# A change to a kernel

A Trainium2 kernel in raw Bass. Each change is traced through the code before it is run; then its result is given, and at the end why.

## The inputs

From the reference program:

~~~python
kernel_name = 'mk_sandwich_d2_jaxref_r8_893c63'
~~~

The reference program's inputs, by name, type and shape:

~~~text
L0_attn_x: float32 [4, 512, 256]
L0_attn_A_log: float32 [256, 16]
L0_attn_D: float32 [256]
L0_attn_W_xproj: float32 [96, 256]
L0_attn_W_dt: float32 [256, 64]
L0_attn_b_dt: float32 [256]
L0_ffn_gamma: float32 [256]
L0_ffn_beta: float32 [256]
L0_ffn_weight: float32 [256, 256]
L0_ffn_bias: float32 [256]
L0_ffn_alpha: float32 [256]
L1_attn_W_delta: float32 [256, 128]
L1_attn_W_dt: float32 [128, 256]
L1_attn_b_dt: float32 [256]
L1_attn_W_B: float32 [256, 16]
L1_attn_W_C: float32 [256, 16]
L1_attn_A_log: float32 [256, 16]
L1_attn_D: float32 [256]
L1_ffn_gate_w: float32 [16, 256]
L1_ffn_w1: float32 [16, 176, 256]
L1_ffn_w2: float32 [16, 256, 176]
L1_ffn_w3: float32 [16, 176, 256]
L1_ffn_sw1: float32 [352, 256]
L1_ffn_sw2: float32 [256, 352]
L1_ffn_sw3: float32 [352, 256]
~~~

## The kernel

This version passes the check below. Parts that the changes do not touch are left out, as marked.

~~~python
import concourse.bass as bass
from concourse import mybir
from contextlib import ExitStack
F32 = mybir.dt.float32
BF16 = mybir.dt.bfloat16
U32 = mybir.dt.uint32
ALU = mybir.AluOpType
ACT = mybir.ActivationFunctionType
AX = mybir.AxisListType
P = 128
D = 256
H = D // P
BATCH, SEQ = 4, 512
T = BATCH * SEQ
C = T // P
CQ = 4
Q = C // CQ
N = 16
RANK = (64, 128)
E = 16
ES = 18
INTER = 176
IR = INTER - P
EPS = 1e-5
UNITS = N * H
STATE_RING, ABAR_RING, CREP_RING = 8, 2, 4
TILES = 2 * T // P + E - 1
LOADS = 4
AHEAD = 2
SHARED_FIRST = 10
REP = 2
def sandwich_kernel(nc, x, eye, spread, a_log, d_skip, w_in, w_dt, b_dt, gamma, beta, weight, bias, alpha,
                    gate_wt, upper, counts, w13, w2, x_sorted, y_sorted, out):
    ctx = ExitStack()
    with ctx:
        def sb(name, shape, dt=F32):
            return ctx.enter_context(nc.sbuf_tensor(name, shape, dt))
        def sem(name):
            return ctx.enter_context(nc.semaphore(name))
        X = sb("residual", [P, C, D])
# ... lines 41 to 85 left out
        cut = [0]
        def part(*shape):
            size = 1
            for n in shape:
                size *= n
            view = route[:, cut[0]:cut[0] + size]
            cut[0] += size
            return view.rearrange("p (a b) -> p a b", a=shape[0])
# ... lines 94 to 124 left out
        bank = [ctx.enter_context(nc.psum_tensor(f"bank{i}", [P, 512], F32)) for i in range(8)]
# ... lines 126 to 135 left out
        var_ready, std_ready = sem("var_ready"), sem("std_ready")
        scale_ready = {name: sem(f"scale_ready_{name}") for name in ("x_norm", "y_add", "f_norm", "r_add", "m_norm")}
        norm_ready = sem("norm_ready")
        tr_ready, tr_copied = sem("tr_ready"), sem("tr_copied")
# ... lines 140 to 173 left out
        out_ready = sem("out_ready")
        into_ssm = ["x_stat", "x_norm", "turn", "proj", "pre", "err"]
        softplus = ["log", "dt"]
        out_of_ssm = ["y_turn", "y_stat", "y_add"]
        routing = ["x_stat", "x_norm", "turn", "gate", "softmax", "pick"]
        combine = [("gates", 3), ("m_add", 0), ("gates", 5), ("m_add", 1), ("gates", C - SHARED_FIRST),
                   ("m_stat", 0), ("m_stat", 1), ("m_add", 2), ("m_norm", 0), ("m_stat", 2), ("m_norm", 1), ("m_add", 3), ("m_out", 0), ("m_stat", 3), ("m_norm", 2), ("m_out", 1), ("m_norm", 3), ("m_out", 2), ("m_out", 3)]
        ffn = ["f_stat", "g_stat", "f_norm", "f_turn", "f_mm", "f_back", "r_stat", "r_add"]
        normaliser = {"x_norm": "DVE", "y_add": "ACT", "f_norm": "ACT", "r_add": "ACT", "m_norm": "ACT"}
        def norm_of(name, l):
            return {"x_norm": (tok_a, X, norm_ready), "f_norm": (tok_a, X, g_normed),
                    "y_add": (f_tok[l - 1], f_tok[l - 1], y_normed), "r_add": (f_tok[0], f_tok[0], r_normed),
                    "m_norm": (f_moe, f_moe, m_normed)}[name]
        block = ctx.enter_context(nc.Block())
        def normalise_by(engine, name, q, l):
            dst, src, signal = norm_of(name, l)
            for c in range(q * CQ, (q + 1) * CQ):
                ins = engine.tensor_scalar(dst[:, c, :], src[:, c, :], mom[:, c, 0:1], rstd[:, c:c + 1], ALU.subtract, ALU.mult)
                ins.then_inc(signal, 1)
# ... lines 193 to 225 left out
            def tile_load(at, i):
                if i >= LOADS:
                    sp.wait_ge(xt_ready, at(i - LOADS + 1))
                sp.dma_start(tile_x[:, i % LOADS, :], x_tiles[at.slice(i)].rearrange("t p d -> (t p) d"))\
                  .then_inc(x_loaded[i % LOADS], 16)
            def tile_store(at, i):
                sp.wait_ge(ty_copied, at(i + 1))
                sp.dma_start(y_tiles[at.slice(i)].rearrange("t p d -> (t p) d"), tile_y[:, i % LOADS, :])\
                  .then_inc(y_stored[i % LOADS], 16)
# ... lines 235 to 252 left out
        def _(dve):
# ... lines 254 to 256 left out
            def done(ins, times=1):
                steps[0] += times
                return ins.then_inc(dve_done, 1)
            def settle():
                dve.wait_ge(dve_done, steps[0])
            def stat(src, q, ready=None, count=0, each=1):
                for c in range(q * CQ, (q + 1) * CQ):
                    j = c - q * CQ
                    if ready is not None and j % each == 0:
                        dve.wait_ge(ready, count + j // each + 1)
                    done(dve.bn_stats(st6[:, c, :], src[:, c, :]))
                settle()
                for c in range(q * CQ, (q + 1) * CQ):
                    ins = dve.bn_aggr(mom[:, c, :], st6[:, c, :])
                ins.then_inc(var_ready, 1)
                norms[0] += 1
                stat_of[q] = norms[0]
            def scale(name, q, l):
                g = slice(q * CQ, (q + 1) * CQ)
                dve.wait_ge(std_ready, stat_of[q])
                if name == "f_norm":
                    done(dve.reciprocal(std[:, g], std[:, g]))
                    settle()
# ... lines 280 to 292 left out
            def stage(name, q, l):
                g = slice(q * CQ, (q + 1) * CQ)
                t = slice(q * SEQ, (q + 1) * SEQ)
                k = l * Q + q
                if name == "x_stat":
                    if l == 0:
                        dve.wait_ge(ld_x[q], 16)
# ... lines 300 to 302 left out
                    else:
                        stat(X, q, y_added, (Q + q) * CQ)
                elif name == "x_norm":
                    if l:
                        dve.wait_ge(ytr_copied, l * Q * H)
                    scale(name, q, l)
                elif name == "proj":
                    dve.wait_ge(bc_high, k + 1)
                    dve.tensor_tensor(state[:, q, :], bank[1][:, :], bcT[:, t], ALU.subtract).then_inc(bc_rest, 1)
                elif name == "pre":
                    dve.wait_ge(bc_mid, k + 1)
                    dve.tensor_tensor(bcT[96:P, t], state[96:P, q, :], bcT[96:P, t], ALU.subtract).then_inc(bc_ready, 1)
                elif name == "err":
                    for h in range(H):
                        i = k * H + h + 1
# ... lines 318 to 324 left out
                    for h in range(H):
                        dve.wait_ge(err_ready, k * H + h + 1)
                        done(dve.tensor_tensor(dtT[:, h, t], dtT[:, h, t], uT[:, h, t], ALU.subtract))
                elif name == "dt":
                    settle()
                    for h in range(H):
                        dve.wait_ge(ln_ready, k * H + h + 1)
                        dve.tensor_tensor(dtT[:, h, t], dtT[:, h, t], w_buf[:, h, t], ALU.add).then_inc(dt_ready, 1)
                    for h in range(H - 1):
                        dve.wait_ge(dt_ready, k * H + h + 1)
                        done(dve.tensor_tensor(uT[:, h, t], dtT[:, h, t], feat_a[:, h, t], ALU.mult))
                elif name == "y_stat":
                    stat(f_tok[l - 1], q, ytr_copied, ((l - 1) * Q + q) * 2, 2)
                elif name == "y_add":
                    scale(name, q, l)
                elif name == "f_stat":
                    stat(X, q, y_added, q * CQ)
                elif name == "g_stat":
                    dve.wait_ge(std_ready, stat_of[q])
                    done(dve.reciprocal(rstd[:, g], std[:, g]))
# ... lines 345 to 349 left out
                    stat_of[q] = norms[0]
                elif name == "f_norm":
                    scale(name, q, l)
                elif name == "f_mm":
                    for h in range(H):
                        dve.wait_ge(ffn_ready, q * H + h + 1)
                        dve.tensor_scalar(feat_a[:, h, t], bank[4 + h][:, :], bias_sb[:, h:h + 1], alpha_sb[:, h:h + 1],
                                          ALU.add, ALU.mult).then_inc(scaled, 1)
                elif name == "r_stat":
                    stat(f_tok[0], q, ftok_copied, q * 2, 2)
                elif name == "r_add":
                    scale(name, q, l)
                elif name == "softmax":
                    dve.wait_ge(gate_ready, q + 1)
                    done(dve.tensor_reduce(row[:, g], logits[q], AX.X, ALU.max))
                    settle()
                    dve.tensor_tensor(probs[:, g, :], logits[q], row[:, g].unsqueeze(2).to_broadcast([P, CQ, E]),
                                      ALU.subtract).then_inc(sm_in, 1)
                elif name == "pick":
                    dve.wait_ge(sm_out, q + 1)
                    done(dve.tensor_reduce(row[:, g], probs[:, g, :], AX.X, ALU.add))
# ... lines 371 to 391 left out
            def ssm_weights(l):
                dve.wait_ge(ld_ssm[l], 80)
                dve.wait_ge(a_exp_ready, l + 1)
                dve.tensor_scalar(a_sb[l][:, :, :], a_sb[l][:, :, :], -1.0, None, ALU.mult).then_inc(a_ready, 1)
                for h in range(H):
                    ins = dve.tensor_scalar(ddiag[:, h, :], ident[:, :], dskip_sb[l][:, h:h + 1], None, ALU.mult)
                ins.then_inc(ddiag_ready, 1)
# ... lines 399 to 449 left out
            def shared_gates(n):
                for i in range(shared_done[0], shared_done[0] + n):
                    dve.wait_ge(silu_ready, i + 1)
                    dve.tensor_tensor(gated[:, i % 2, :], silu[:, i % 2, :], bank[i % 2][:, INTER:2 * INTER],
                                      ALU.mult).then_inc(gated_ready, 1)
                shared_done[0] += n
# ... lines 456 to 491 left out
            def tile_in(at, i):
                dve.wait_ge(xt_ready, at(i + 1))
                dve.tensor_copy(tile_xT[:, i % 2].rearrange("p h t -> p (h t)"), work[i % 2][:, 0:D]).then_inc(xt_copied, 1)
            def tile_gate(at, i):
                dve.wait_ge(tsilu_ready, at(i + 1))
                dve.tensor_tensor(gated[:, i % 2, :], silu[:, i % 2, :], bank[i % 2][:, INTER:2 * INTER],
                                  ALU.mult).then_inc(tgated_ready, 1)
            def tile_out(at, i):
                if i >= LOADS:
                    dve.wait_ge(y_stored[i % LOADS], at.stored(i))
                dve.wait_ge(ty_ready, at(i + 1))
                dve.tensor_copy(tile_y[:, i % LOADS, :], ysum[i % 2][:, 0:D]).then_inc(ty_copied, 1)
            def tile_step(at, i):
                if i >= 0:
                    tile_gate(at, i)
                if i + 2 < TILES:
                    tile_in(at, i + 2)
                if i >= 1:
                    tile_out(at, i - 1)
# ... lines 511 to 533 left out
        def _(act):
            roots, norms = [0], dict.fromkeys(scale_ready, 0)
            def root(q):
                g = slice(q * CQ, (q + 1) * CQ)
                roots[0] += 1
                act.wait_ge(var_ready, roots[0])
                act.activation(std[:, g], mom[:, g, 1], ACT.Sqrt, bias=eps_sb[:, 0:1]).then_inc(std_ready, 1)
            def normalise(name, q, l):
                norms[name] += 1
                act.wait_ge(scale_ready[name], norms[name])
                dst, src, signal = norm_of(name, l)
                for c in range(q * CQ, (q + 1) * CQ):
                    act.activation(dst[:, c, :], src[:, c, :], ACT.Identity, scale=rstd[:, c:c + 1], bias=shift[:, c:c + 1])\
                       .then_inc(signal, 1)
            def stage(name, q, l):
                g = slice(q * CQ, (q + 1) * CQ)
                t = slice(q * SEQ, (q + 1) * SEQ)
                k = l * Q + q
                if name in ("x_stat", "y_stat", "f_stat", "g_stat", "r_stat", "m_stat"):
                    root(q)
                elif name in norms:
                    if normaliser[name] == "ACT":
                        normalise(name, q, l)
                elif name == "turn":
                    for h in range(H):
                        act.wait_ge(tr_ready, k * H + h + 1)
                        act.activation(feat_a[:, h, t], work[h][:, :], ACT.Copy).then_inc(tr_copied, 1)
                elif name == "proj":
                    act.wait_ge(proj_ready, 2 * k + 1)
                    act.activation(dtpT[0:RANK[l], t], bank[0][0:RANK[l], :], ACT.Copy).then_inc(proj_copied, 1)
                    act.wait_ge(proj_ready, 2 * k + 2)
                    act.activation(bcT[:, t], bank[1][:, :], ACT.Copy).then_inc(bc_high, 1)
                elif name == "pre":
                    act.wait_ge(bc_rest, k + 1)
                    act.activation(bcT[64:P, t], state[64:P, q, :], ACT.Copy).then_inc(bc_mid, 1)
# ... lines 569 to 573 left out
                    for h in range(H):
                        act.wait_ge(pre_used, k * H + h + 1)
                        act.activation(uT[:, h, t], uT[:, h, t], ACT.Exp, scale=-1.0).then_inc(exp_ready, 1)
                elif name == "log":
                    for h in range(H):
                        act.wait_ge(err_ready, k * H + h + 1)
                        act.activation(w_buf[:, h, t], w_buf[:, h, t], ACT.Ln).then_inc(ln_ready, 1)
                elif name == "y_turn":
                    for j in range(2):
                        act.wait_ge(ytr_ready, ((l - 1) * Q + q) * 2 + j + 1)
                        act.activation(f_tok[l - 1][:, q * CQ + 2 * j:q * CQ + 2 * j + 2, :],
                                       bank[j][:, :].rearrange("p (c d) -> p c d", c=2), ACT.Copy).then_inc(ytr_copied, 1)
                elif name == "f_turn":
                    if q == 0:
                        act.wait_ge(fsign_in, 2)
# ... lines 589 to 593 left out
                    for h in range(H):
                        act.wait_ge(ftr_ready, q * H + h + 1)
                        act.activation(a_signT[:, h, t], bank[2 + h][:, :], ACT.Sign, scale=gamma_sb[:, h:h + 1],
                                       bias=beta_sb[:, h:h + 1]).then_inc(ftr_copied, 1)
                elif name == "softmax":
                    act.wait_ge(sm_in, q + 1)
                    act.activation(probs[:, g, :], probs[:, g, :], ACT.Exp).then_inc(sm_out, 1)
                elif name == "f_back":
                    for j in range(2):
                        act.wait_ge(ftok_ready, q * 2 + j + 1)
# ... lines 604 to 610 left out
                def state_n(b, n, first):
                    if n >= CREP_RING or (n < AHEAD and not first):
                        act.wait_ge(hc_ready, b * UNITS + (base + H * (n - CREP_RING + 1)))
                    act.wait_ge(crep_ready, b * N + (nbase + n + 1))
                    for h in range(H):
                        u = n * H + h
                        part = slice(h * SEQ // H, (h + 1) * SEQ // H)
                        if not (first and u < ABAR_RING):
                            act.wait_ge(h_ready, b * UNITS + (base + u + 1 - ABAR_RING))
                        act.activation(crep[:, n % CREP_RING, part], cps[n % REP][:, part], ACT.Copy).then_inc(crep_copied, 1)
                        act.activation(abar[u % ABAR_RING][:, :], dtT[:, h, bass.ds(b * SEQ, SEQ)], ACT.Exp,
                                       scale=a_sb[l][:, h, n:n + 1]).then_inc(abar_ready, 1)
                def sequence(b, last):
                    for n in range(AHEAD, N):
                        state_n(b, n, False)
                    if not last:
                        for n in range(AHEAD):
                            state_n(b + 1, n, False)
                    act.wait_ge(state_free, b * UNITS + (base + UNITS + STATE_RING))
                    act.nop()
                    for h in range(H):
                        act.activation(yT[:, h, bass.ds(b * SEQ, SEQ)], ysum[h][:, :], ACT.Copy).then_inc(ysum_free, 1)
# ... lines 633 to 650 left out
            def shared(lo, hi):
                for i in range(2 * lo, 2 * hi + 2):
                    if i < 2 * hi:
                        act.wait_ge(up_ready, i + 1)
                        act.activation(silu[:, i % 2, :], bank[i % 2][:, 0:INTER], ACT.Silu).then_inc(silu_ready, 1)
                    if 2 * lo <= i - 1 < 2 * hi:
                        act.wait_ge(gT_ready, i)
                        turned_out((i - 1) % 2).then_inc(gT_copied, 1)
                    c = (i - 2) // 2
                    if i % 2 and c >= lo:
                        act.wait_ge(moe_ready, c + 1)
                        act.activation(f_moe[:, c, :], ysum[c % 2][:, 0:D], ACT.Copy).then_inc(moe_copied, 1)
            def turned_out(k):
                act.activation(gatedT[:, k, 0, :], bank[2 + k][:, 0:P], ACT.Copy)
                return act.activation(gatedT[0:IR, k, 1, :], bank[2 + k][0:IR, P:2 * P], ACT.Copy)
            def tile_step(at, i):
                if 0 <= i + 1 < TILES:
                    act.wait_ge(tup_ready, at(i + 2))
                    act.activation(silu[:, (i + 1) % 2, :], bank[(i + 1) % 2][:, 0:INTER], ACT.Silu).then_inc(tsilu_ready, 1)
                if i >= 0:
                    act.wait_ge(tgT_ready, at(i + 1))
                    turned_out(i % 2).then_inc(tgT_copied, 1)
# ... lines 673 to 678 left out
        def _(pool):
# ... lines 680 to 683 left out
            def product(l):
                base = l * BATCH * UNITS
                with pool.Fori(0, BATCH) as b:
                    for u in range(UNITS):
                        n, h = u // H, u % H
                        if h == 0:
                            pool.wait_ge(crep_copied, b * UNITS + (base + H * (n + 1)))
                        pool.wait_ge(h_ready, b * UNITS + (base + u + 1))
                        s = state[:, u % STATE_RING, :]
                        pool.tensor_tensor(s, s, crep[:, n % CREP_RING, :], ALU.mult).then_inc(hc_ready, 1)
            norms = dict.fromkeys(scale_ready, 0)
            def stage(name, q, l):
                g = slice(q * CQ, (q + 1) * CQ)
                if name in norms and normaliser[name] == "Pool":
                    norms[name] += 1
                    pool.wait_ge(scale_ready[name], norms[name])
                    normalise_by(pool, name, q, l)
                if name in ("y_add", "r_add"):
                    f, f_normed, x_added = (f_tok[l - 1], y_normed, y_added) if name == "y_add" else (f_tok[0], r_normed, r_added)
                    for c in range(q * CQ, (q + 1) * CQ):
                        n = ((l - 1) * C if name == "y_add" else 0) + c + 1
                        pool.wait_ge(f_normed, n)
                        pool.tensor_tensor(X[:, c, :], X[:, c, :], f[:, c, :], ALU.add).then_inc(x_added, 1)
                elif name == "dt":
                    k = l * Q + q
                    t = slice(q * SEQ, (q + 1) * SEQ)
# ... lines 710 to 726 left out
            for k in range(LOADS):
                pool.wait_ge(y_stored[k], 16 * len(range(k, TILES, LOADS)))
            for q in range(Q):
                for k in range(2):
# ... lines 731 to 735 left out
        def _(pe):
            def stage(name, q, l):
                t = slice(q * SEQ, (q + 1) * SEQ)
                k = l * Q + q
                if name == "turn":
                    pe.wait_ge(norm_ready, (k + 1) * CQ)
                    if k:
                        pe.wait_ge(tr_copied, k * H)
                    for h in range(H):
# ... lines 745 to 747 left out
                        ins.then_inc(tr_ready, 1)
                elif name == "proj":
                    r = RANK[l]
                    if q == 0:
                        pe.wait_ge(ld_ssm[l], 80)
                        pe.wait_ge(bcw_ready, l + 1)
                        if l:
                            pe.wait_ge(ftok_copied, Q * 2)
                    if k:
                        pe.wait_ge(proj_copied, k)
                        pe.wait_ge(bc_rest, k)
                    pe.wait_ge(tr_copied, (k + 1) * H)
                    for h in range(H):
                        ins = pe.matmul(bank[0][0:r, :], win_sb[l][:, h, 0:r], feat_a[:, h, t], start=h == 0, stop=h == H - 1)
                    ins.then_inc(proj_ready, 1)
                    for h in range(H):
                        ins = pe.matmul(bank[1][:, :], bcw_sb[l][:, h].rearrange("p k j -> p (k j)"), feat_a[:, h, t],
                                        start=h == 0, stop=h == H - 1)
                    ins.then_inc(proj_ready, 1)
                elif name == "pre":
                    pe.wait_ge(proj_copied, k + 1)
                    if l and q == 0:
                        pe.wait_ge(ftr_copied, Q * H)
                    if k:
                        pe.wait_ge(pre_used, k * H)
                    for h in range(H):
                        pe.matmul(bank[2 + h][:, :], wdt_sb[l][:, h * P:(h + 1) * P], dtpT[0:RANK[l], t],
                                  start=True, stop=True).then_inc(pre_ready, 1)
                elif name == "gate":
                    if q == 0:
                        pe.wait_ge(ld_gate, 48)
                    pe.wait_ge(tr_copied, (k + 1) * H)
                    for j in range(CQ):
                        c = q * CQ + j
                        for h in range(H):
                            ins = pe.matmul(logits[q][:, j, :], feat_a[:, h, c * P:(c + 1) * P], gatew_sb[:, h, :],
                                            start=h == 0, stop=h == H - 1)
                    ins.then_inc(gate_ready, 1)
                elif name == "y_turn":
                    pe.wait_ge(ysum_free, H + ((l - 1) * BATCH + q + 1) * H)
                    if q:
                        pe.wait_ge(ytr_copied, ((l - 1) * Q + q) * H)
                    for j in range(2):
                        for i in range(2):
                            c = q * CQ + 2 * j + i
                            for h in range(H):
                                ins = pe.transpose(bank[j][:, (i * H + h) * P:(i * H + h + 1) * P],
                                                   yT[:, h, c * P:(c + 1) * P], ident[:, :])
                        ins.then_inc(ytr_ready, 1)
                elif name == "f_turn":
                    if q == 0:
                        pe.wait_ge(fsign_out, 1)
                        for i in range(H):
                            for h in range(H):
                                o = bank[4][:, 0:D].bitcast(BF16)[:, i * D + h * P:i * D + (h + 1) * P]
                                ins = pe.transpose(o, fw_sign[:, h, i * P:(i + 1) * P], ident_bf[:, :])
                        ins.then_inc(fwT_ready, 1)
                    pe.wait_ge(g_normed, (q + 1) * CQ)
                    if q:
                        pe.wait_ge(ftr_copied, q * H)
                    for h in range(H):
                        for j in range(CQ):
                            ins = pe.transpose(bank[2 + h][:, j * P:(j + 1) * P], tok_a[:, q * CQ + j, h * P:(h + 1) * P],
                                               ident[:, :])
                        ins.then_inc(ftr_ready, 1)
                elif name == "f_mm":
                    if q == 0:
                        pe.wait_ge(fwT_copied, 1)
                    else:
                        pe.wait_ge(scaled, q * H)
                    pe.wait_ge(ftr_copied, (q + 1) * H)
                    for i in range(H):
                        for h in range(H):
                            ins = pe.matmul(bank[4 + i][:, :], fw_signT[:, h, i * P:(i + 1) * P], a_signT[:, h, t],
                                            start=h == 0, stop=h == H - 1)
                        ins.then_inc(ffn_ready, 1)
                elif name == "f_back":
                    pe.wait_ge(scaled, (q + 1) * H)
                    pe.wait_ge(ytr_copied if q == 0 else ftok_copied, Q * 2 if q == 0 else q * 2)
                    for j in range(2):
                        for i in range(2):
                            c = q * CQ + 2 * j + i
                            for h in range(H):
                                ins = pe.transpose(bank[j][:, (i * H + h) * P:(i * H + h + 1) * P],
                                                   feat_a[:, h, c * P:(c + 1) * P], ident[:, :])
                        ins.then_inc(ftok_ready, 1)
            def scan(l):
                base, nbase = l * BATCH * UNITS, l * BATCH * N
                pe.wait_ge(bc_ready, (l + 1) * BATCH)
                pe.wait_ge(ddiag_ready, l + 1)
                pe.wait_ge(pre_used, (l + 1) * BATCH * H)
                def replicate(b, n, first=False):
                    rhs = bcT[:, bass.ds(b * SEQ, SEQ)]
                    if not first:
                        pe.wait_ge(b_ready, b * UNITS + (base + H * (n + 1 - REP)))
                    pe.matmul(brep[n % REP][:, :], spread_bf[:, n:n + 1].to_broadcast([P, P]), rhs,
                              start=True, stop=True).then_inc(brep_ready, 1)
                    if not first:
                        pe.wait_ge(crep_copied, b * UNITS + (base + H * (n + 1 - REP)))
                    pe.matmul(cps[n % REP][:, :], spread_bf[:, N + n:N + n + 1].to_broadcast([P, P]), rhs,
                              start=True, stop=True).then_inc(crep_ready, 1)
                def sequence(b, last):
                    for n in range(N):
                        if n + REP < N:
                            replicate(b, n + REP)
                        elif not last:
                            replicate(b + 1, n + REP - N)
                        for h in range(H):
                            u = n * H + h
                            if n == 0:
                                pe.wait_ge(ysum_free, b * H + (l * BATCH * H + h + 1))
                            pe.wait_ge(hc_ready, b * UNITS + (base + u + 1))
                            pe.matmul(ysum[h][:, :], ident[:, :], state[:, u % STATE_RING, :], start=n == 0,
                                      stop=n == N - 1).then_inc(state_free, 1)
                        if N // 2 <= n < N // 2 + H:
                            h = n - N // 2
                            pe.matmul(ysum[h][:, :], ddiag[:, h, :], feat_a[:, h, bass.ds(b * SEQ, SEQ)], start=False, stop=False)
                for n in range(REP):
                    replicate(0, n, True)
                with pe.Fori(0, BATCH - 1) as b:
                    sequence(b, False)
                sequence(BATCH - 1, True)
            pe.sem_inc(state_free, STATE_RING)
            pe.sem_inc(ysum_free, H)
            pe.wait_ge(ld_ident, 16)
            for name, q in [*in_turn(into_ssm), *in_turn(softplus)]:
                stage(name, q, 0)
            scan(0)
            for name, q in [*in_turn(out_of_ssm + ffn + into_ssm), *in_turn(softplus)]:
                stage(name, q, 1)
            scan(1)
            for name, q in in_turn(out_of_ssm + routing):
                stage(name, q, 2)
            def up(xT, e, k):
                for h in range(H):
                    ins = pe.matmul(bank[k][:, 0:2 * INTER], xT[h], w13_sb[:, h, e, :], start=h == 0, stop=h == H - 1)
                return ins
            def turn(k):
                pe.transpose(bank[2 + k][:, 0:P], gated[:, k, 0:P], ident[:, :])
                return pe.transpose(bank[2 + k][0:IR, P:2 * P], gated[:, k, P:INTER], ident[:, :])
            def down(o, e, k, first, last):
                pe.matmul(ysum[o][:, 0:D], gatedT[:, k, 0, :], w2a[:, e, :], start=first, stop=False)
                return pe.matmul(ysum[o][:, 0:D], gatedT[0:IR, k, 1, :], w2b[:, e, :], start=False, stop=last)
            def expert_rows():
                pe.wait_ge(onehot_ready, Q)
                flat = picked.rearrange("p c e -> p (c e)")
                pe.matmul(work[0][:, 0:C * E], upper_sb[:, :], flat, start=True, stop=True)
                pe.matmul(work[1][:, 0:C * E], ones[:, :], flat, start=True, stop=True).then_inc(prefix_ready, 1)
            def shared(lo, hi):
                for i in range(2 * lo, 2 * hi + 2):
                    if i < 2 * hi:
                        if i >= 2:
                            pe.wait_ge(gated_ready, i - 1)
                        c = i // 2
                        up([feat_a[:, h, c * P:(c + 1) * P] for h in range(H)], E + i % 2, i % 2).then_inc(up_ready, 1)
                    if i == 1:
                        expert_rows()
                    if 2 * lo <= i - 1 < 2 * hi:
                        pe.wait_ge(gated_ready, i)
                        turn((i - 1) % 2).then_inc(gT_ready, 1)
                    if i - 2 >= 2 * lo:
                        j = i - 2
                        c = j // 2
                        pe.wait_ge(gT_copied, j + 1)
                        if j % 2 == 0 and c >= 2:
                            pe.wait_ge(moe_copied, c - 1)
                        ins = down(c % 2, E + j % 2, j % 2, j % 2 == 0, j % 2 == 1)
                        if j % 2:
                            ins.then_inc(moe_ready, 1)
            expert_reg = [pe.alloc_register(f"expert{k}") for k in range(LOADS)]
            def expert(i):
                return pe.snap(expert_reg[i % LOADS], min_val=0, max_val=E - 1)
            def tile_step(at, i):
                if 0 <= i + 1 < TILES:
                    pe.reg_load(expert_reg[(i + 1) % LOADS], tile_e[0:1, at.slice(i + 1)])
                if i + 2 < TILES:
                    j = i + 2
                    pe.wait_ge(x_loaded[j % LOADS], at.loaded(j))
                    for h in range(H):
                        if h and i >= 3:
                            pe.wait_ge(ty_copied, at(i - 2))
                        ins = pe.transpose(work[j % 2][:, h * P:(h + 1) * P], tile_x[:, j % LOADS, h * P:(h + 1) * P], ident[:, :])
                    ins.then_inc(xt_ready, 1)
                if 0 <= i + 1 < TILES:
                    pe.wait_ge(xt_copied, at(i + 2))
                    up([tile_xT[:, (i + 1) % 2, h, :] for h in range(H)], bass.ds(expert(i + 1), 1), (i + 1) % 2).then_inc(tup_ready, 1)
                if i >= 0:
                    pe.wait_ge(tgated_ready, at(i + 1))
                    turn(i % 2).then_inc(tgT_ready, 1)
                if i >= 1:
                    tile_down(at, i - 1)
            def tile_down(at, i):
                if i >= TILES - 3:
                    pe.wait_ge(ty_copied, i - 1)
                pe.wait_ge(tgT_copied, at(i + 1))
                down(i % 2, bass.ds(expert(i), 1), i % 2, True, True).then_inc(ty_ready, 1)
            pe.wait_ge(ld_w13, 16 * H)
            pe.wait_ge(ld_w2, 32)
            shared(0, SHARED_FIRST)
            pe.wait_ge(moe_copied, SHARED_FIRST)
            pe.wait_ge(experts_ready, 1)
            run_tiles(pe, tile_step)
            tile_down(Tile(), TILES - 1)
            pe.wait_ge(ty_copied, TILES)
            shared(SHARED_FIRST, C)
def in_turn(stages):
    for step in range(len(stages) + Q - 1):
        for q in range(Q):
            if 0 <= step - q < len(stages):
                yield stages[step - q], q
class Tile:
    def __init__(self, m=None):
        self.m = m
    def __call__(self, i):
        return i if self.m is None else self.m * LOADS + i
    def loaded(self, i):
        n = 16 * (i // LOADS + 1)
        return n if self.m is None else self.m * 16 + n
    def stored(self, i):
        n = 16 * (i // LOADS)
        return n if self.m is None else self.m * 16 + n
    def slice(self, i):
        return slice(i, i + 1) if self.m is None else bass.ds(self.m * LOADS + i, 1)
def run_tiles(engine, step):
    first = LOADS + 2
    rounds = (TILES - 2 - first) // LOADS
    for i in range(-2, first):
        step(Tile(), i)
    with engine.Fori(0, rounds) as m:
        for k in range(LOADS):
            step(Tile(m), first + k)
    for i in range(first + rounds * LOADS, TILES):
        step(Tile(), i)
def kernel(**inputs):
    import numpy as np
    import concourse.bacc as bacc
    from concourse import mybir as mb
    from concourse.bass_utils import run_bass_kernel_spmd as launch
    i = {k: np.asarray(v) for k, v in inputs.items()}
    sw1, sw3 = (i[f"L1_ffn_{n}"].reshape(ES - E, INTER, D) for n in ("sw1", "sw3"))
    sw2 = i["L1_ffn_sw2"].reshape(D, ES - E, INTER).transpose(1, 0, 2)
    w1, w3, w2 = (np.concatenate([i[f"L1_ffn_{n}"], s]) for n, s in (("w1", sw1), ("w3", sw3), ("w2", sw2)))
    arrays = {
        "x": i["L0_attn_x"].reshape(T, D),
        "eye": np.eye(P, dtype=np.float32),
        "spread": np.concatenate([np.eye(2 * N), 0 * np.eye(2 * N), np.eye(2 * N), np.eye(2 * N)]).astype(np.float32),
        "a_log0": i["L0_attn_A_log"], "a_log1": i["L1_attn_A_log"],
        "d_skip0": i["L0_attn_D"].reshape(H, P).T, "d_skip1": i["L1_attn_D"].reshape(H, P).T,
        "w_in0": i["L0_attn_W_xproj"].T,
        "w_in1": np.concatenate([i["L1_attn_W_delta"], i["L1_attn_W_B"], i["L1_attn_W_C"]], axis=1),
        "w_dt0": i["L0_attn_W_dt"].T, "w_dt1": i["L1_attn_W_dt"],
        "b_dt0": i["L0_attn_b_dt"].reshape(H, P).T, "b_dt1": i["L1_attn_b_dt"].reshape(H, P).T,
        "weight": i["L0_ffn_weight"],
        **{n: i[f"L0_ffn_{n}"].reshape(H, P).T for n in ("gamma", "beta", "bias", "alpha")},
        "gate_wt": i["L1_ffn_gate_w"].T, "upper": np.triu(np.ones((P, P), np.float32), 1),
        "counts": np.concatenate([np.arange(E), P * np.arange(E), np.arange(TILES),
                                  np.arange(E * C) % C != 0]).astype(np.float32),
        "w13": np.concatenate([w1, w3], axis=1).transpose(0, 2, 1), "w2": w2.transpose(0, 2, 1),
    }
    arrays = {k: np.ascontiguousarray(v) for k, v in arrays.items()}
    nc = bacc.Bacc("TRN2", target_bir_lowering=False, num_devices=1)
    ap = {k: nc.dram_tensor(k, v.shape, mb.dt.from_np(v.dtype), kind="ExternalInput").ap() for k, v in arrays.items()}
    for k in ("a_log", "d_skip", "w_in", "w_dt", "b_dt"):
        ap[k] = [ap.pop(f"{k}{l}") for l in range(2)]
    ap["out"] = nc.dram_tensor("out", (T, D), F32, kind="ExternalOutput").ap()
    for k in ("x_sorted", "y_sorted"):
        ap[k] = nc.dram_tensor(k, (TILES * P, D), F32, kind="Internal").ap()
    sandwich_kernel(nc, **ap)
    r = launch(nc, [arrays], core_ids=[0])
    return r.results[0]["out"].reshape(BATCH, SEQ, D)
~~~

## The check

Each version is built for the chip and then run in the instruction-level simulator with its race detector on. The run must end, and the outputs must be finite and agree with the reference within bounds. A version can fail by a data race, a semaphore race, a deadlock, NaN or inf, wrong values, a read of memory that it has not written, or a refusal by the build. The simulator fills memory that was never written with NaN and refuses most reads of bytes that still belong to an earlier tile.

## Change 1, to the kernel above

~~~diff
--- before.py
+++ after.py
@@ -951,10 +951,10 @@
             pe.wait_ge(ty_copied, TILES)
             shared(SHARED_FIRST, C)
 def in_turn(stages):
-    for step in range(len(stages) + Q - 1):
+    for step in range(len(stages) + 2 * Q - 2):
         for q in range(Q):
-            if 0 <= step - q < len(stages):
-                yield stages[step - q], q
+            if 0 <= step - 2 * q < len(stages):
+                yield stages[step - 2 * q], q
 class Tile:
     def __init__(self, m=None):
         self.m = m
~~~

### Trace

1. The diff has one file and two hunks of effect, both in `in_turn`. (a) The step range grows from `len(stages) + Q - 1` to `len(stages) + 2 * Q - 2`. (b) The stage index changes from `step - q` to `step - 2 * q`, in both the test and the yield. No buffer, bank, shape or semaphore is named. What moves is the order in which each engine's stream visits the (stage, q) pairs.

2. Range check, Q = C // CQ = 16 // 4 = 4. Stage s of quarter q now falls in step s + 2q, where it was s + q. The last pair is s = len - 1, q = 3, in step len + 5. The range `len + 6` ends at len + 5, so every pair is yielded exactly once. Nothing is lost here.

3. First list on PE, `into_ssm` at l = 0: turn is s = 2, proj 3, pre 4. Turn q comes in step 2 + 2q.
 - Turn 1 waits `tr_copied` at k * H = 2, met by ACT's turn 0 two steps earlier.
 - Proj 1 (step 5) waits `proj_copied` 1 and `bc_rest` 1, both from proj 0 in step 3.
 - Pre 1 (step 6) waits `pre_used` 2, produced in the pre stage, in the part of it left out, for q = 0 in step 4.
 - The last, pre 3 in step 10, follows the same pattern with pre 2 in step 8.

 Waits against quarter q - 1 thus have more slack than before. The `softplus` list has two stages, so quarters run one after another in it; `dt` q waits only on `err_ready` and `ln_ready` counts of its own k.

4. Question: do the counting handshakes still pair, such as `roots[0]` on ACT with `norms[0]` on DVE? Both count in visiting order. Under one common generator the n-th statistic is the same quarter on both engines. The calls of `in_turn` on DVE, ACT and Pool are left out; PE's are printed.

5. The combined list, `out_of_ssm + ffn + into_ssm` at l = 1, has 17 stages: y_turn 0, y_stat 1, y_add 2, f_stat 3, g_stat 4, f_norm 5, f_turn 6, f_mm 7, f_back 8, r_stat 9, r_add 10, x_stat 11, x_norm 12, turn 13, proj 14, pre 15, err 16. Waits for all four quarters of an earlier stage need testing, since the last quarter is now six steps late instead of three.
 - f_back 0 waits `ytr_copied` at Q * 2 = 8. Y_turn 3 lies in step 0 + 6 = 6, and f_back 0 in step 8. Met.
 - x_norm 0 on DVE waits `ytr_copied` at l * Q * H = 8, in step 12. Met.
 - pre 0 waits `ftr_copied` at Q * H = 8. F_turn 3 lies in step 12, pre 0 in step 15. Met, if PE gets there.
 - proj 0 waits `pe.wait_ge(ftok_copied, Q * 2)`, guarded by `q == 0` and `if l:`, both true at l = 1. F_back 3 lies in step 8 + 6 = 14, and proj 0 lies in step 14 + 0 = 14: the same step.

6. Order inside step 14: `for q in range(Q)` ascends, so q = 0 yields proj first, q = 1 yields x_norm (12), q = 2 yields r_add (10), q = 3 yields f_back (8). PE therefore meets proj 0 before f_back 3. Formerly f_back 3 was in step 11 and proj 0 in step 14.

7. Question: can `ftok_copied` reach 8 without f_back 3? DVE's r_stat passes `ftok_copied, q * 2, 2`, so for q = 3 its last wait is 8: two copies a quarter, with 8 standing for the last copy of quarter 3. ACT's f_back begins each copy with `act.wait_ge(ftok_ready, q * 2 + j + 1)`; for q = 3 these are 7 and 8. The only printed increments of `ftok_ready` are PE's two per f_back, 6 after quarters 0 to 2. The body of ACT's copy is left out, but its wait is printed. So `ftok_copied` stops at 6.

8. PE's stream is in order for a wait: f_back 3 stands behind proj 0's wait for 8. PE waits for ACT, and ACT waits for a PE instruction not yet issued. The cycle does not depend on timing.

9. Could something earlier fail first? F_turn 0 (step 6) now precedes y_turn 3 (step 6), so its weight transposes into bank 4 no longer follow that wait on `ysum_free`. They still wait for `fsign_out`, whose producer and the aliases of the banks are left out, so no race can be asserted from the printed lines. The third list, with routing, is never reached.

10. Forecast: the closed cycle at proj 0 of layer 1 is certain on every schedule; the bank 4 question is only possible. The run should stop in a deadlock, PE on `ftok_copied` and ACT on `ftok_ready`.

Verdict before the run: it deadlocks (chance of passing: 2 in 100).

### Result

The version deadlocked.

~~~text
DeadlockException: Deadlock detected!
simulate(): machine quiescent with 30 timeline(s) still parked — deadlock:
  core 0 I-2636: parked on SemWait { wait: SyncWait { sync_type: semaphore, id: 137, ant_name: Some("proj_ready"), wait_mode: sem_ge_imm, wait_value: Some(9), wait_reg: None }, receive_overhead_ns: 8 }
  core 0 I-3760: parked on SemWait { wait: SyncWait { sync_type: semaphore, id: 129, ant_name: Some("r_normed"), wait_mode: sem_ge_imm, wait_value: Some(9), wait_reg: None }, receive_overhead_ns: 35 }
[cut]
~~~

## Why change 1 failed

Another version passed the same check. Against the failing version:

~~~diff
--- before.py
+++ after.py
@@ -950,11 +950,12 @@
             tile_down(Tile(), TILES - 1)
             pe.wait_ge(ty_copied, TILES)
             shared(SHARED_FIRST, C)
+LENGTH = {"y_turn": 4, "y_stat": 4, "y_add": 6, "f_stat": 4, "g_stat": 2, "f_norm": 5, "f_turn": 5, "f_mm": 4, "f_back": 5,
+          "r_stat": 4, "r_add": 6, "x_stat": 4, "x_norm": 4, "turn": 5, "proj": 9, "pre": 9, "err": 6, "log": 2, "dt": 4,
+          "gate": 6, "softmax": 3, "pick": 6}
 def in_turn(stages):
-    for step in range(len(stages) + 2 * Q - 2):
-        for q in range(Q):
-            if 0 <= step - 2 * q < len(stages):
-                yield stages[step - 2 * q], q
+    start = {name: sum(LENGTH[s] for s in stages[:i]) for i, name in enumerate(stages)}
+    yield from sorted(((name, q) for name in stages for q in range(Q)), key=lambda x: (start[x[0]] + 5 * x[1], -x[1]))
 class Tile:
     def __init__(self, m=None):
         self.m = m
~~~

The combined layer-1 list has 17 stages, `f_back` at index 8 and `proj` at 14. With `step - 2 * q`, `f_back` 3 falls in step 8 + 6 = 14, the step of `proj` 0. `for q in range(Q)` yields `proj` 0 first.

There PE meets `pe.wait_ge(ftok_copied, Q * 2)`, that is 8. Quarters 0 to 2 of `f_back` supply 6; the other two copies belong to quarter 3, which both PE and ACT reach only after `proj` 0. ACT itself, at k = 4, sits at `act.wait_ge(proj_ready, 2 * k + 1)`: the reported 9. Pool waits for `r_normed` 9, the first chunk of `r_add` 2, which ACT issues after `proj` 0 in that step. PE's own line is cut, so its wait is likely.

The rule comes from the code: each engine's wait stands before its later stages. The passing `in_turn` sorts by `start` plus 5 per quarter: `f_back` 3 at 34 + 15 = 49, `proj` 0 at 62. That cures the cycle. In the kernel before the change, `f_back` 3 stood in step 11 and `proj` 0 in 14.

A chip would hang too: the Trainium skill's page Debugging Trainium Hangs names unsatisfiable semaphore waits as a cause.

The trace in hindsight. The forecast was right. Steps 5 and 6 decided it: both stages fall in step 14, and `proj` 0 comes first.

Step 10 is false in "ACT on `ftok_ready`". ACT follows the same order, so it stops earlier, at `proj` 0, on `proj_ready` 9. The printed ACT code gives 2 * 4 + 1 = 9.

Step 3 misnames the waits of `dt`: in the printed DVE code it waits on `ln_ready`, `dt_ready` and `settle()`, while `err_ready` is the wait of `log`. This does not touch the forecast.

Step 4 rested on left-out calls of `in_turn` on DVE, ACT and Pool; the `proj_ready` and `r_normed` waits fit the common order.

Step 9's doubt about bank 4 cannot be settled from the printed code: its aliases are left out. The passing version has `y_turn` 3 at 15 before `f_turn` 0 at 25, so that order is restored.

To carry over. When the skew between quarters in a shared stage order changes, find each wait for all quarters of an earlier stage and compare the last quarter's position with the waiting stage's, ties included. Then walk every engine through that order, since each may park at its own earlier wait.
